# A change to a kernel

A Trainium2 kernel in raw Bass. Each change is traced through the code before it is run; then its result is given, and at the end why.

## The inputs

From the reference program:

~~~python
kernel_name = 'mk_gnn_preln_d1_gnn_r64_40eea1'
~~~

The reference program's inputs, by name, type and shape:

~~~text
x: float32 [100000, 128]
src: int32 [25000]
dst: int32 [25000]
edge_attr_64: float32 [25000, 64]
L0_gnn_msg_w1: float32 [192, 128]
L0_gnn_msg_b1: float32 [128]
L0_gnn_msg_w2: float32 [128, 128]
L0_gnn_msg_b2: float32 [128]
L0_gnn_upd_w1: float32 [256, 128]
L0_gnn_upd_b1: float32 [128]
L0_gnn_upd_w2: float32 [128, 128]
L0_gnn_upd_b2: float32 [128]
~~~

## The kernel

This version passes the check below. Parts that the changes do not touch are left out, as marked.

~~~python
import concourse.bass as bass
from concourse import mybir
from concourse.alu_op_type import AluOpType as ALU
from contextlib import ExitStack
def bass_preln_gnn(
    nc: bass.Bass,
    x: bass.AP,
    src: bass.AP,
    dst: bass.AP,
    edge_attr: bass.AP,
    msg_w1: bass.AP,
    msg_b1: bass.AP,
# ... lines 13 to 19 left out
):
    f32 = mybir.dt.float32
    bf16 = mybir.dt.bfloat16
    i32 = mybir.dt.int32
    ACT = mybir.ActivationFunctionType
    AX = mybir.AxisListType
    NODES, D = x.shape
    EDGES, DE = edge_attr.shape
    EPS = 1e-5
    P = 128
    T = 16
    GN = P * T
    C = 4
    GE = P * C
    Q = T // 4
    G = -(-NODES // GN)
    LAST = G - 1
    R = 4
    TV = 9
    AHEAD = 2
    assert 2 * DE == P and C == 4 and T == 16 and 8 < TV < 12
    assert G == -(-EDGES // GE) and LAST % R == 0
    NODE_LAST = NODES - GN
    EDGE_LAST = EDGES - GE
    CARRY_LAST = EDGE_LAST - 1 - (LAST - 1) * GE
# ... lines 45 to 50 stand in the diff
    SW = EDGES // SB
    FLAT = 4 * SW + (4 + SB) * GE + 2
    assert SW * SB == EDGES
    ctx = ExitStack()
    with ctx:
        def sb(name, shape, dt=f32):
            return ctx.enter_context(nc.sbuf_tensor(name, shape, dt))
        def ps(name):
            return ctx.enter_context(nc.psum_tensor(name, [P, 512], f32))
        def sem(name):
            return ctx.enter_context(nc.semaphore(name))
        mask_dram = nc.dram_tensor("mask_dram", [G, GE], bf16, kind="Internal").ap()
        src_sorted = nc.dram_tensor("src_sorted", [EDGES, 1], i32, kind="Internal").ap()
        dst_sorted = nc.dram_tensor("dst_sorted", [EDGES, 1], i32, kind="Internal").ap()
        erow_dram = nc.dram_tensor("erow_dram", [G * GE, D], f32, kind="Internal").ap()
        attr_sorted = nc.dram_tensor("attr_sorted", [EDGES, DE], f32, kind="Internal").ap()
        W1a = sb("W1a", [D, D])
# ... lines 68 to 77 stand in the diff
        ident = sb("ident", [P, P])
        ones = sb("ones", [P, P])
        pad = sb("pad", [1, 2])
        xin = [sb(f"xin{s}", [P, T, D]) for s in range(R)]
        y = [sb(f"y{s}", [P, T, D]) for s in range(2)]
        hT = [sb(f"hT{s}", [D, 512]) for s in range(2)]
        uT = [sb(f"uT{q}", [D, 4, P]) for q in range(Q)]
        xs = [sb(f"xs{s}", [P, C, D]) for s in range(R)]
        xd = [sb(f"xd{s}", [P, C, D]) for s in range(R)]
        ys = [sb(f"ys{s}", [P, C, D]) for s in range(2)]
# ... lines 88 to 90 left out
        run = [sb(f"run{s}", [D, GE]) for s in range(2)]
        hsT, hdT, eaT = sb("hsT", [D, GE]), sb("hdT", [D, GE]), sb("eaT", [P, 2 * P])
        zT, ueT = sb("zT", [D, GE]), sb("ueT", [D, C, P])
# ... lines 94 to 101 left out
        DEXT = FLAT - GE - 2
        dext = flat[0:G, DEXT:DEXT + GE + 2].bitcast(i32)
        d_prev, d_cur, d_next = dext[:, 0:GE], dext[:, 1:GE + 1], dext[:, 2:GE + 2]
        srow = ueT[0:G, :, :].rearrange("g c p -> g (c p)").bitcast(i32)
        gidx = sb("gidx", [G, 1], i32)
# ... lines 107 to 118 stand in the diff
        skip = sb("skip", [P, 1])
        flags = sb("flags", [1, 2], i32)
        bT = [ps("bT0"), ps("bT1")]
# ... lines 122 to 127 stand in the diff
        s_store = [sem(f"s_store{s}") for s in range(R)]
        s_keep = [sem(f"s_keep{s}") for s in range(R)]
        s_scat = [sem(f"s_scat{s}") for s in range(R)]
        s_late, s_back = sem("s_late"), sem("s_back")
        s_w, s_dext, s_srow, s_mstore = sem("s_w"), sem("s_dext"), sem("s_srow"), sem("s_mstore")
        s_fill, s_ident, s_iota = sem("s_fill"), sem("s_ident"), sem("s_iota")
        s_idc, s_bad = sem("s_idc"), sem("s_bad")
        s_sorted_keys = sem("s_sorted_keys")
        s_flag_ps, s_flag = sem("s_flag_ps"), sem("s_flag")
        s_mrow, s_idf, s_idx_ps, s_idx = sem("s_mrow"), sem("s_idf"), sem("s_idx_ps"), sem("s_idx")
        s_w2t_ps, s_w2t, s_v_ps, s_v = sem("s_w2t_ps"), sem("s_w2t"), sem("s_v_ps"), sem("s_v")
        s_ln = sem("s_ln")
        s_root = sem("s_root")
        s_tiles_stats = sem("s_tiles_stats")
        s_y = sem("s_y")
        s_ye = sem("s_ye")
        s_y2, s_y3 = sem("s_y2"), sem("s_y3")
        s_c2 = sem("s_c2")
        p_hT, p_ea, p_hs, p_hd = sem("p_hT"), sem("p_ea"), sem("p_hs"), sem("p_hd")
        p_pre, p_z, p_m, p_out, p_oute = (sem(n) for n in ("p_pre", "p_z", "p_m", "p_out", "p_oute"))
# ... lines 148 to 153 stand in the diff
        dst_blk = flat[0:G, 0:SW].bitcast(i32)
        pos_blk = flat[0:G, SW:2 * SW]
        cmp_a, cmp_b = flat[0:G, 2 * SW:3 * SW], flat[0:G, 3 * SW:4 * SW]
        base_f = 4 * SW
        own = flat[0:G, base_f:base_f + GE]
        own_b = flat[0:G, base_f + GE:base_f + 2 * GE]
# ... lines 160 to 165 stand in the diff
        def filled(i, k, slots):
            return (R // slots) * i + k // slots + 1
        def node_rows(t, base):
            return t[bass.ds(base, GN), :].rearrange("(p t) d -> p t d", t=T)
        def attr_rows(t, base):
            return t[bass.ds(base, GE), :].rearrange("(c p) d -> p c d", c=C)
        def col(v):
            return v.rearrange("(n a) -> n a", a=1)
        W_LOADS = 13 * 16
        block = ctx.enter_context(nc.Block())
        @block.sync
        def _(sp):
# ... lines 178 to 194 stand in the diff
                for b in range(SB):
                    if b:
                        sp.wait_ge(r_step, 4 * GE * b)
                    sp.dma_start(dst_blk, dst[b * SW:(b + 1) * SW].partition_broadcast(G)).then_inc(r_blk, 16)
                sp.wait_ge(r_rank, 1)
                def attr_column(c):
                    rest = edge_attr[0:LAST * GE, :].rearrange("(g n) d -> g n d", n=GE)[:, c, :]
                    sp.dma_start(attr_row[0:LAST, :], rest).then_inc(r_row, 16)
                    sp.dma_start(attr_row[LAST:G, :], edge_attr[bass.ds(c + EDGE_LAST, 1), :]).then_inc(r_row, 16)
                attr_column(0)
                with sp.Fori(1, GE) as c:
                    sp.wait_ge(r_scat, c * 48)
                    attr_column(c)
# ... lines 208 to 220 stand in the diff
            def load_edges(g, base, s):
                m = mask_dram[bass.ds(g, 1), :].rearrange("a n -> (a n)")
                sp.dma_start(mask[s][:, :], m.partition_broadcast(P)).then_inc(s_ea[s], 16)
                with sp.If(unsorted != 0):
                    sp.dma_start(ea[s][:, :, :], attr_rows(attr_sorted, base)).then_inc(s_ea[s], 16)
                with sp.If(unsorted == 0):
# ... lines 227 to 229 left out
            def keep_rows(g, s):
                sp.wait_ge(v_oute, g + 1)
                sp.dma_start(erow_dram[bass.ds(g * GE, GE), :].rearrange("(p c) d -> p c d", c=C),
                             xd[s][:, :, :]).then_inc(s_keep[s], 16)
# ... lines 234 to 262 left out
            for k in range(R):
                step(LAST // R - 1, k)
            last_step()
            for k in range(R):
                sp.wait_ge(s_keep[k], 16 * (LAST // R))
                sp.wait_ge(s_store[k], 16 * (LAST // R + Q * (k == 0)))
        @block.gpsimd
        def _(pool):
            def carry_wait(n=0):
                pool.tensor_tensor(out=pad[:, n:n + 1], in0=ident[0:1, 0:1], in1=ident[0:1, 0:1], op=ALU.add)
# ... lines 273 to 284 stand in the diff
                pool.iota(pos_blk, pattern=[[1, SW]], base=0, channel_multiplier=0,
                          allow_small_or_imprecise_dtypes=True).then_inc(r_iota, 1)
                pool.iota(own, pattern=[[1, GE]], base=0, channel_multiplier=0,
                          allow_small_or_imprecise_dtypes=True).then_inc(r_iota, 1)
                pool.wait_ge(r_rank, 1)
                pool.wait_ge(s_srow, 32)
                with pool.Fori(0, GE) as c:
                    pool.wait_ge(r_row, (c + 1) * 32)
                    pool.tensor_copy(rank_col, rank[:, bass.ds(c, 1)]).then_inc(r_col, 1)
                    pool.tensor_copy(src_col, srow[:, bass.ds(c, 1)]).then_inc(r_col, 1)
                    pool.tensor_copy(dst_col, dext[:, bass.ds(c + 1, 1)]).then_inc(r_col, 1)
                    pool.wait_ge(r_col, 3 * (c + 1))
                    carry_wait()
                    off = bass.IndirectOffsetOnAxis(rank_col, 0)
                    pool.indirect_dma_start(attr_sorted, off, attr_row, None).then_inc(r_scat, 16)
                    pool.indirect_dma_start(src_sorted, off, src_col, None).then_inc(r_scat, 16)
# ... lines 301 to 306 stand in the diff
                                            bass.IndirectOffsetOnAxis(in_idx[:, g, n, c:c + 1], 0)).then_inc(s_src[g % R], 16)
            def scatter(g, table):
# ... lines 309 to 319 stand in the diff
                    if old >= 0:
                        pool.wait_ge(s_ye, 2 * old + 1)
                    gather(0, xs[n % R], n)
                    if old >= 0:
# ... lines 324 to 329 stand in the diff
                    scatter(g - 1, row_idx)
            pool.wait_ge(v_oute, G)
            pool.wait_ge(s_store[LAST % R], 16 * (LAST // R + Q))
# ... lines 333 to 345 stand in the diff
                    pool.wait_ge(s_back, 16 * (g + 1))
                    pool.wait_ge(s_oi, g + 1)
                    carry_wait()
                    for c in range(C):
                        pool.indirect_dma_start(out, bass.IndirectOffsetOnAxis(o_idx[:, c:c + 1], 0), xd[0][:, c, :], None,
# ... lines 351 to 364 stand in the diff
                        last.then_inc(s_y3, 1)
            def norm_edges(s, r, js):
                for j in js:
                    t, tile, k = (xs[r], ys, j) if j < C else (xd[r], yd, j - C)
                    last = nc.scalar.activation(tile[s][:, k, :], t[:, k, :], ACT.Identity,
# ... lines 370 to 382 stand in the diff
                nc.scalar.activation(st_root[:, j], st_v[:, j], ACT.Sqrt).then_inc(s_root, 1)
            root(0, slice(0, T))
            act.wait_ge(s_w2t_ps, 1)
# ... lines 386 to 398 stand in the diff
            def evac_u(g, k):
                act.wait_ge(p_pre, Q * g + k + 1)
                nc.scalar.activation(uT[k][:, :, :].rearrange("d c p -> d (c p)"), bP[0][:, :], ACT.Relu,
                                     bias=c1[:, 0:1]).then_inc(a_u, 1)
            def group(i, k):
                g, s = R * i + k, k % 2
                more = not isinstance(g, int) or g < LAST
                act.wait_ge(p_hT, Q * g + 2)
                relu_scaled(hT[1][:, :], bT[1][:, :]).then_inc(a_hT, 1)
                act.wait_ge(p_ea, g + 1)
                nc.scalar.activation(eaT[:, :], bM[:, 0:2 * P], ACT.Copy).then_inc(a_ea, 1)
                act.wait_ge(p_hs, g + 1)
                relu_scaled(hsT[:, :], bT[0][:, :]).then_inc(a_hs, 1)
# ... lines 412 to 430 left out
                nc.scalar.activation(ueT[:, :, :].rearrange("d c p -> d (c p)"), run[s][:, :], ACT.Relu,
                                     bias=c1[:, 0:1]).then_inc(a_ue, 1)
                if more:
                    act.wait_ge(s_ln, LN * (g + 3))
                    norm_edges(1 - s, (k + 1) % R, range(0, C))
                evac_u(g, 3)
                if more:
                    norm_edges(1 - s, (k + 1) % R, range(C, NE))
                    act.wait_ge(p_hT, Q * g + 5)
                    relu_scaled(hT[0][:, :], bT[0][:, :]).then_inc(a_hT, 1)
                    norm_tiles(1 - s, (k + 1) % R, range(TV, T - 4))
            for g in range(G):
# ... lines 443 to 531 stand in the diff
                V_.tensor_tensor(out=st_dif[:, j], in0=st[:, j, 1], in1=st[:, j, 4], op=ALU.subtract).then_inc(s_ln, 1)
                V_.scalar_tensor_tensor(out=st_q[:, j], in0=st[:, j, 2], scalar=float(D) * EPS, in1=st[:, j, 5],
                                        op0=ALU.add, op1=ALU.add).then_inc(s_ln, 1)
                V_.tensor_tensor(out=st_sum[:, j], in0=st[:, j, 1], in1=st[:, j, 4], op=ALU.add).then_inc(s_ln, 1)
                dve.wait_ge(s_ln, n + 1)
                V_.tensor_tensor(out=st_dd[:, j], in0=st_dif[:, j], in1=st_dif[:, j], op=ALU.mult).then_inc(s_ln, 1)
                dve.wait_ge(s_ln, n + 3)
                V_.tensor_scalar(mean[s][:, j], st_sum[:, j], 0.5, None, ALU.mult).then_inc(s_ln, 1)
                dve.wait_ge(s_ln, n + 4)
                V_.scalar_tensor_tensor(out=st_v[:, j], in0=st_dd[:, j], scalar=float(D) / 4, in1=st_q[:, j],
                                        op0=ALU.mult, op1=ALU.add).then_inc(s_ln, 1)
# ... lines 543 to 568 left out
            def norm(g, r, q, start=None):
                s = r % 2
                start = 4 * q if start is None else start
                for k in range(start, min(4 * q + 4, TV)):
                    last = norm_tile(s, r, k)
                last.then_inc(s_y, 1)
            dense_tiles = slice(0, T)
            dve.wait_ge(s_x[0], 16)
            stats(0, range(T)).then_inc(s_tiles_stats, 1)
            ln_variance(0, 0, dense_tiles)
            ln_inverse(0, dense_tiles)
            ln_newton1(0, dense_tiles)
# ... lines 581 to 589 stand in the diff
            ln_variance(1, 0, edge_tiles)
            ln_inverse(1, edge_tiles)
# ... lines 592 to 624 stand in the diff
                    dve.wait_ge((s_y2, s_y3)[q - 2], g + 1)
                o = xin[r][:, 4 * q:4 * q + 4, :].rearrange("p t d -> p (t d)")
                V_.tensor_tensor(out=o, in0=bO[q % 2][:, :], in1=o, op=ALU.add).then_inc(v_out, 1)
            def group(i, k):
                g, s = R * i + k, k % 2
                more = not isinstance(g, int) or g < LAST
                if more:
                    nxt = (k + 1) % R
                    dve.wait_ge(s_x[nxt], 16 * filled(i, k + 1, R))
                    dve.wait_ge(s_ln, LN * (g + 2))
                    stats(nxt, range(T)).then_inc(s_tiles_stats, 1)
                    dve.wait_ge(s_src[nxt], 2 * C * 16 * filled(i, k + 1, R))
                    stats(nxt, range(T, NT)).then_inc(s_tiles_stats, 1)
# ... lines 638 to 655 left out
                if more:
                    ln_rstd(g + 2, 1 - s)
                    wait(dve, p_hT, Q * g)
                    dve.wait_ge(s_ln, LN * (g + 3) - 2)
                    norm_tile(1 - s, (k + 1) % R, 0)
                    ln_starts(g + 2, 1 - s, g + 1)
                    norm_tile(1 - s, (k + 1) % R, 1)
# ... lines 663 to 668 stand in the diff
                add_out(g, k % R, 2)
                if not more:
                    add_out(g, k % R, 3)
                dve.wait_ge(p_oute, g + 1)
                o = xd[k % R][:, :, :]
# ... lines 674 to 701 stand in the diff
                return last
            def quarter(s, q):
                return [y[s][:, k, :] for k in range(4 * q, 4 * q + 4)]
            def update(g, k, h):
                pe.wait_ge(a_hT, Q * g + k + 1)
# ... lines 707 to 724 stand in the diff
                pe.wait_ge(s_y, (Q - 1) * g + 2)
                wait(pe, a_hT, Q * g)
                pe.wait_ge(s_ea[s], 32 * filled(i, k, 2))
                wait(pe, v_run, g)
                transposed(bT[1], quarter(s, 1)).then_inc(p_hT, 1)
                transposed(bM, [ea[s][:, c:c + 2, :].rearrange("p c d -> p (c d)") for c in range(0, C, 2)]).then_inc(p_ea, 1)
                wait(pe, a_u, Q * g)
                update(g, 0, hT[0])
                pe.wait_ge(s_ye, 2 * g + 1)
                pe.wait_ge(a_hT, Q * g + 1)
                transposed(bT[0], [ys[s][:, c, :] for c in range(C)]).then_inc(p_hs, 1)
                pe.wait_ge(s_y, (Q - 1) * g + 3)
# ... lines 737 to 740 left out
                wait(pe, a_z, g)
                for h in range(2):
                    mm(bP[1][:, :].rearrange("d (j h p) -> d j h p", j=2, h=2)[:, :, h, :], W1b[h][:, :],
                       eaT[:, :].rearrange("d (j p) -> d j p", j=2), start=h == 0, stop=False)
                pe.wait_ge(a_hs, g + 1)
                mm(bP[1][:, :], W1a[:, :], hsT[:, :], start=False, stop=True).then_inc(p_z, 1)
                pe.wait_ge(a_u, Q * g + 1)
                update(g, 1, hT[1])
                pe.wait_ge(s_ye, 2 * g + 2)
                transposed(bT[0], [yd[s][:, c, :] for c in range(C)]).then_inc(p_hd, 1)
                wait(pe, v_out, Q * g)
# ... lines 752 to 758 stand in the diff
                pe.wait_ge(a_hd, g + 1)
# ... lines 760 to 765 stand in the diff
                output(bO[1], uT[1]).then_inc(p_out, 1)
                pe.wait_ge(v_out, Q * g + 1)
                bias(bO[0], g)
                pe.wait_ge(a_u, Q * g + 3)
                update(g, 3, hT[1])
                output(bO[0], uT[2]).then_inc(p_out, 1)
                if more:
                    pe.wait_ge(s_y, (Q - 1) * g + 4)
# ... lines 774 to 779 stand in the diff
                if more:
                    update_edges()
                pe.wait_ge(v_out, Q * g + 2)
                bias(bO[1], g)
                pe.wait_ge(a_u, Q * g + 4)
                output(bO[1], uT[3]).then_inc(p_out, 1)
# ... lines 786 to 807 left out
~~~

## The check

Each version is built for the chip and then run in the instruction-level simulator with its race detector on. The run must end, and the outputs must be finite and agree with the reference within bounds. A version can fail by a data race, a semaphore race, a deadlock, NaN or inf, wrong values, a read of memory that it has not written, or a refusal by the build. The simulator fills memory that was never written with NaN and refuses most reads of bytes that still belong to an earlier tile.

## Change 1, to the kernel above

~~~diff
--- before.py
+++ after.py
@@ -45,6 +45,8 @@
     FAR = 1 << 20
     SQD = float(D) ** 0.5
     NT = T + 2 * C
+    NB = 65
+    FIRST = 2 * AHEAD * C
     LN = 12
     NE = 6
     SB = 10
@@ -68,10 +70,10 @@
         W1b = [sb(f"W1b{h}", [P, D]) for h in range(2)]
         W2, W2T, U1b, V = sb("W2", [D, D]), sb("W2T", [D, D]), sb("U1b", [D, D]), sb("V", [D, D])
         U1a, U2 = sb("U1a", [D, D]), sb("U2", [D, D])
-        b1, b2, c1 = sb("b1", [D, 1]), sb("b2", [D, 3]), sb("c1", [D, 1])
-        c2 = sb("c2", [3, 2 * D])
-        c2_hi, c2_mid, c2_lo = (sb(n, [3, 2 * D], bf16) for n in ("c2_hi", "c2_mid", "c2_lo"))
-        c2_rest, c2_rest2, c2_sum, c2_sum2 = (sb(n, [3, 2 * D]) for n in ("c2_rest", "c2_rest2", "c2_sum", "c2_sum2"))
+        b1, b2, c1 = sb("b1", [D, 1]), sb("b2", [D, NB]), sb("c1", [D, 1])
+        c2 = sb("c2", [P, 2 * D])
+        c2_hi, c2_mid, c2_lo = (sb(n, [NB, 2 * D], bf16) for n in ("c2_hi", "c2_mid", "c2_lo"))
+        c2_rest, c2_rest2 = (sb(n, [NB, 2 * D]) for n in ("c2_rest", "c2_rest2"))
         c2_parts = sb("c2_parts", [P, 4, D], bf16)
         vb_parts = sb("vb_parts", [P, D], bf16)
         ones_b = sb("ones_b", [P, GE], bf16)
@@ -107,12 +109,14 @@
         bound = sb("bound", [G, 1])
         lastg = sb("lastg", [G, 1])
         far_flag = sb("far_flag", [G, 1])
-        sf, df, wf = hsT[0:G, :], hdT[0:G, :], zT[0:G, :]
-        same_next, bad, first = (uT[n][0:G, :, :].rearrange("g c p -> g (c p)") for n in range(1, Q))
+        dkey = hdT[0:G, :]
+        raw = run[0][0:FIRST, 0:P].bitcast(i32)
+        rawf = run[0][0:FIRST, P:2 * P]
         bad_sum = sb("bad_sum", [G, 2])
         mrow = sb("mrow", [G, GE], bf16)
         in_idx, out_idx = sb("in_idx", [P, G, 2, C], i32), sb("out_idx", [P, G, C], i32)
         starts = sb("starts", [P, G, C])
+        first_idx = sb("first_idx", [P, 2, AHEAD, C], i32)
         row_idx = sb("row_idx", [P, G, C], i32)
         o_idx = sb("o_idx", [P, C], i32)
         rank_col, src_col, dst_col = (o_idx[0:G, n:n + 1] for n in range(3))
@@ -122,6 +126,7 @@
         bP = [ps("bP0"), ps("bP1")]
         bO = [ps("bO0"), ps("bO1")]
         bM, bE = ps("bM"), ps("bE")
+        late_ps = bE[:, C * G:C * G + 1]
         s_x = [sem(f"s_x{s}") for s in range(R)]
         s_ea = [sem(f"s_ea{s}") for s in range(2)]
         s_src = [sem(f"s_src{s}") for s in range(R)]
@@ -148,6 +153,8 @@
         a_hT, a_ea, a_hs, a_hd, a_u, a_z, a_ue = (sem(n) for n in ("a_hT", "a_ea", "a_hs", "a_hd", "a_u", "a_z", "a_ue"))
         v_run, v_out, v_oute = sem("v_run"), sem("v_out"), sem("v_oute")
         v_init = sem("v_init")
+        s_raw, s_rawf, s_first_ps, s_first = sem("s_raw"), sem("s_rawf"), sem("s_first_ps"), sem("s_first")
+        s_again, s_gathered, s_zero = sem("s_again"), sem("s_gathered"), sem("s_zero")
         r_blk, r_step, r_rank, r_row, r_scat, r_dma = (sem(n) for n in ("r_blk", "r_step", "r_rank", "r_row", "r_scat", "r_dma"))
         r_iota, r_col = sem("r_iota"), sem("r_col")
         s_skip, s_oi = sem("s_skip"), sem("s_oi")
@@ -160,6 +167,7 @@
         part = flat[0:G, base_f + 2 * GE:base_f + 2 * GE + SB * GE].rearrange("p (b c) -> p b c", b=SB)
         rank = flat[0:G, base_f + (2 + SB) * GE:base_f + (3 + SB) * GE].bitcast(i32)
         attr_row = cmp_a[:, 0:DE]
+        sf, df, wf, same_next, bad, first = (part[:, n, :] for n in range(6))
         def wait(eng, s, count):
             if not (isinstance(count, int) and count <= 0):
                 eng.wait_ge(s, count)
@@ -178,17 +186,21 @@
             def load_x(base, s):
                 sp.dma_start(xin[s][:, :, :], node_rows(x, base)).then_inc(s_x[s], 16)
             def load_keys(d):
-                mid = bass.AP(tensor=d.tensor, offset=d.offset + GE - 1, ap=[[GE, LAST - 1], [1, GE + 2]])
-                sp.dma_start(dext[1:LAST, :], mid).then_inc(s_dext, 16)
+                for a, b in ((1, 33), (33, LAST)):
+                    mid = bass.AP(tensor=d.tensor, offset=d.offset + a * GE - 1, ap=[[GE, b - a], [1, GE + 2]])
+                    sp.dma_start(dext[a:b, :], mid).then_inc(s_dext, 16)
                 sp.dma_start(dext[0:1, 1:GE + 2], d[0:GE + 1].rearrange("(a n) -> a n", a=1)).then_inc(s_dext, 16)
                 sp.dma_start(dext[LAST:G, 0:GE + 1], d[EDGE_LAST - 1:EDGES].rearrange("(a n) -> a n", a=1)).then_inc(s_dext, 16)
             def load_src(v):
                 sp.dma_start(srow[0:LAST, :], v[0:LAST * GE].rearrange("(g n) -> g n", n=GE)).then_inc(s_srow, 16)
                 sp.dma_start(srow[LAST:G, :], v[EDGE_LAST:EDGES].rearrange("(g n) -> g n", n=GE)).then_inc(s_srow, 16)
+            for n, d in enumerate((src, dst)):
+                sp.dma_start(raw[n * AHEAD * C:(n + 1) * AHEAD * C, :],
+                             d[0:AHEAD * GE].rearrange("(m p) -> m p", p=P)).then_inc(s_raw, 16)
             sp.wait_ge(s_fill, 2)
             load_keys(dst)
+            load_x(0, 0)
             load_src(src)
-            load_x(0, 0)
             sp.wait_ge(s_flag, 1)
             unsorted = sp.value_load(flags[0:1, 0:1])
             with sp.If(unsorted != 0):
@@ -208,13 +220,16 @@
                 sp.wait_ge(r_scat, GE * 48)
                 load_keys(dst_sorted.rearrange("n a -> (n a)"))
                 load_src(src_sorted.rearrange("n a -> (n a)"))
-                sp.wait_ge(s_dext, 96)
+                sp.wait_ge(s_dext, 128)
                 sp.wait_ge(s_srow, 64)
-            sp.wait_ge(s_dext, 48)
+            sp.wait_ge(s_dext, 64)
             sp.wait_ge(s_srow, 32)
             sp.sem_inc(s_sorted_keys, 1)
             load_x(GN, 1)
             load_x(2 * GN, 2)
+            with sp.If(unsorted != 0):
+                sp.wait_ge(s_again, AHEAD * 2 * C * 16)
+            sp.sem_inc(s_gathered, 1)
             sp.wait_ge(s_mrow, 1)
             sp.dma_start(mask_dram, mrow[:, :]).then_inc(s_mstore, 16)
             sp.wait_ge(s_mstore, 16)
@@ -273,12 +288,40 @@
             pool.memset(dext[:, 0:1], -1).then_inc(s_fill, 1)
             pool.memset(dext[:, GE + 1:GE + 2], FAR).then_inc(s_fill, 1)
             pool.iota(gidx[:, :], pattern=[[0, 1]], base=0, channel_multiplier=1).then_inc(s_iota, 1)
+            pool.memset(b2[:, :], 0.0).then_inc(s_zero, 1)
             pool.memset(ident[:, :], 0.0).then_inc(s_ident, 1)
             pool.memset(ones[:, :], 1.0).then_inc(s_ident, 1)
             pool.wait_ge(s_ident, 2)
             pool.affine_select(out=ident[:, :], in_=ident[:, :], compare_op=ALU.not_equal, fill=1.0,
                                base=0, pattern=[[-1, P]], channel_multiplier=1).then_inc(s_ident, 1)
             pool.wait_ge(s_ident, 3)
+            def first_gather(g):
+                for n, t in enumerate((xs[g], xd[g])):
+                    for c in range(C):
+                        pool.indirect_dma_start(t[:, c, :], None, x,
+                                                bass.IndirectOffsetOnAxis(first_idx[:, n, g, c:c + 1], 0)).then_inc(s_src[g], 16)
+            def split_biases():
+                pool.wait_ge(s_w, W_LOADS)
+                pool.wait_ge(s_v, 2)
+                pool.wait_ge(v_init, 6)
+                pool.tensor_copy(c2_hi[:, :], c2[0:NB, :]).then_inc(s_c2, 1)
+                pool.wait_ge(s_c2, 1)
+                pool.tensor_tensor(out=c2_rest[:, :], in0=c2[0:NB, :], in1=c2_hi[:, :], op=ALU.subtract).then_inc(s_c2, 1)
+                pool.wait_ge(s_c2, 2)
+                pool.tensor_copy(c2_mid[:, :], c2_rest[:, :]).then_inc(s_c2, 1)
+                pool.wait_ge(s_c2, 3)
+                pool.tensor_tensor(out=c2_rest2[:, :], in0=c2_rest[:, :], in1=c2_mid[:, :], op=ALU.subtract).then_inc(s_c2, 1)
+                pool.wait_ge(s_c2, 4)
+                pool.tensor_copy(c2_lo[:, :], c2_rest2[:, :]).then_inc(s_c2, 1)
+                pool.wait_ge(s_c2, 5)
+                for row, t in ((0, c2_hi), (32, c2_mid), (64, c2_lo)):
+                    pool.tensor_copy(vb_parts[row:row + 1, :], t[row:row + 1, D:2 * D]).then_inc(s_c2, 1)
+                    pool.tensor_copy(c2_parts[row:row + 1, :, :], t[row:row + 1, 0:D].rearrange("p (a d) -> p a d", a=1)
+                                     .to_broadcast([1, 4, D])).then_inc(s_c2, 1)
+            pool.wait_ge(s_first, 1)
+            first_gather(0)
+            split_biases()
+            first_gather(1)
             pool.wait_ge(s_flag, 1)
             unsorted = pool.value_load(flags[0:1, 0:1])
             with pool.If(unsorted != 0):
@@ -301,6 +344,13 @@
                     pool.indirect_dma_start(dst_sorted, off, dst_col, None).then_inc(r_scat, 16)
                     pool.wait_ge(r_scat, (c + 1) * 48)
                     carry_wait(1)
+                pool.wait_ge(s_idx, 3)
+                for g in range(AHEAD):
+                    pool.wait_ge(s_src[g], 2 * C * 16)
+                    for n, t in enumerate((xs[g], xd[g])):
+                        for c in range(C):
+                            pool.indirect_dma_start(t[:, c, :], None, x,
+                                                    bass.IndirectOffsetOnAxis(in_idx[:, g, n, c:c + 1], 0)).then_inc(s_again, 16)
             def gather(n, t, g):
                 for c in range(C):
                     pool.indirect_dma_start(t[:, c, :], None, x,
@@ -309,11 +359,7 @@
                 for c in range(C):
                     pool.indirect_dma_start(out, bass.IndirectOffsetOnAxis(table[:, g, c:c + 1], 0), xd[g % R][:, c, :], None,
                                             bounds_check=NODES - 1, oob_is_err=False).then_inc(s_scat[g % R], 16)
-            pool.wait_ge(s_idx, 2)
-            for g in range(AHEAD):
-                gather(0, xs[g % R], g)
-                gather(1, xd[g % R], g)
-            pool.wait_ge(s_idx, 5)
+            pool.wait_ge(s_idx, 3)
             for g in range(G):
                 n, old = g + AHEAD, g + AHEAD - R
                 if n < G:
@@ -324,6 +370,10 @@
                         pool.wait_ge(s_scat[n % R], 16 * C * (old // R + 1))
                         pool.wait_ge(s_keep[n % R], 16 * (old // R + 1))
                     gather(1, xd[n % R], n)
+                if g == 1:
+                    pool.wait_ge(s_idx, 5)
+                    pool.wait_ge(s_flag, 2)
+                    late = pool.value_load(flags[0:1, 1:2])
                 if g > 0:
                     pool.wait_ge(v_oute, g)
                     pool.wait_ge(s_store[(g - 1) % R], 16 * ((g - 1) // R + 1))
@@ -333,13 +383,10 @@
             for k in range(R):
                 pool.wait_ge(s_scat[k], 16 * C * (LAST // R))
             scatter(LAST, out_idx)
-            for k in range(R):
-                pool.wait_ge(s_scat[k], 16 * C * (LAST // R + (k == 0)))
-            pool.wait_ge(s_flag, 2)
-            late = pool.value_load(flags[0:1, 1:2])
             with pool.If(late != 0):
                 for k in range(R):
                     pool.wait_ge(s_keep[k], 16 * (LAST // R))
+                    pool.wait_ge(s_scat[k], 16 * C * (LAST // R + (k == 0)))
                 with pool.Fori(0, LAST) as g:
                     pool.tensor_copy(o_idx[:, :], out_idx[:, g, :]).then_inc(s_oi, 1)
                     pool.dma_start(xd[0][:, :, :], erow_dram[bass.ds(g * GE, GE), :].rearrange("(p c) d -> p c d", c=C)).then_inc(s_back, 16)
@@ -351,14 +398,18 @@
                                                 bounds_check=NODES - 1, oob_is_err=False).then_inc(s_late, 16)
                     pool.wait_ge(s_late, 16 * C * (g + 1))
                     carry_wait(1)
+            for k in range(R):
+                pool.wait_ge(s_scat[k], 16 * C * (LAST // R + (k == 0)))
         @block.scalar
         def _(act):
             def relu_scaled(o, i):
                 return nc.scalar.activation(o, i, ACT.Relu, scale=SQD)
-            def norm_tiles(s, r, js):
+            def norm_tiles(s, r, js, first=False):
                 for j in js:
                     last = nc.scalar.activation(y[s][:, j, :], xin[r][:, j, :], ACT.Identity,
                                                 scale=rstd[s][:, j:j + 1], bias=shift[s][:, j:j + 1])
+                    if first and j in (3, 7, TV - 1):
+                        last.then_inc(s_y, 1)
                     if j == 3 * T // 4 - 1:
                         last.then_inc(s_y2, 1)
                     if j == T - 1:
@@ -370,13 +421,12 @@
                                                 scale=rstd[s][:, T + j:T + j + 1], bias=shift[s][:, T + j:T + j + 1])
                     if k == C - 1:
                         last.then_inc(s_ye, 1)
-            act.wait_ge(s_dext, 48)
-            act.wait_ge(v_init, 4)
-            for t, v in ((W2[:, :], msg_w2), (U1b[:, :], upd_w1[D:2 * D, :]), (b2[:, 0:1], col(msg_b2)), (b2[:, 1:2], col(msg_b2)),
-                         (b2[:, 2:3], col(msg_b2)), (b1[:, :], col(msg_b1)), (c1[:, :], col(upd_b1)),
+            act.wait_ge(s_zero, 1)
+            act.wait_ge(v_init, 2)
+            for t, v in ((W2[:, :], msg_w2), (U1b[:, :], upd_w1[D:2 * D, :]), (b2[:, 0:1], col(msg_b2)), (b2[:, 32:33], col(msg_b2)),
+                         (b2[:, 64:65], col(msg_b2)), (U1a[:, :], upd_w1[0:D, :]), (c1[:, :], col(upd_b1)),
                          (W1a[:, :], msg_w1[0:D, :]), (W1b[0][0:DE, :], msg_w1[D:D + DE, :]), (W1b[1][DE:P, :], msg_w1[D:D + DE, :]),
-                         (U1a[:, :], upd_w1[0:D, :]), (U2[:, :], upd_w2),
-                         (c2[:, 0:D], upd_b2.partition_broadcast(3))):
+                         (b1[:, :], col(msg_b1)), (U2[:, :], upd_w2), (c2[:, 0:D], upd_b2.partition_broadcast(P))):
                 act.dma_start(t, v).then_inc(s_w, 16)
             def root(chain, j=slice(0, NT)):
                 act.wait_ge(s_ln, LN * chain + 6)
@@ -386,13 +436,14 @@
             nc.scalar.activation(W2T[:, :], bM[:, 0:D], ACT.Copy).then_inc(s_w2t, 1)
             act.wait_ge(s_v_ps, 1)
             nc.scalar.activation(V[:, :], bE[:, 0:D], ACT.Copy).then_inc(s_v, 1)
-            nc.scalar.activation(c2[:, D:2 * D], bE[0:3, D:2 * D], ACT.Copy).then_inc(s_v, 1)
+            nc.scalar.activation(c2[0:NB, D:2 * D], bE[0:NB, D:2 * D], ACT.Copy).then_inc(s_v, 1)
             act.wait_ge(s_v, 2)
             act.wait_ge(s_w, W_LOADS)
+            act.wait_ge(s_ln, LN)
+            norm_tiles(0, 0, range(0, T // 2), True)
             act.wait_ge(p_hT, 1)
             relu_scaled(hT[0][:, :], bT[0][:, :]).then_inc(a_hT, 1)
-            act.wait_ge(s_ln, LN)
-            norm_tiles(0, 0, range(TV, T - 4))
+            norm_tiles(0, 0, range(T // 2, T - 4), True)
             root(1, slice(T, NT))
             act.wait_ge(s_ln, 2 * LN)
             norm_edges(0, 0, range(NE))
@@ -443,89 +494,29 @@
                 group(g // R, g % R)
         @block.vector
         def _(dve):
-            nc.vector.memset(run[1][:, :], 0.0).then_inc(v_init, 1)
-            nc.vector.memset(ones_b[:, :], 1.0).then_inc(v_init, 1)
             for h in range(2):
                 nc.vector.memset(W1b[h][:, :], 0.0).then_inc(v_init, 1)
+            nc.vector.memset(ones_b[:, :], 1.0).then_inc(v_init, 1)
+            nc.vector.memset(vb_parts[:, :], 0.0).then_inc(v_init, 1)
+            dve.wait_ge(s_raw, 32)
+            nc.vector.tensor_copy(rawf, raw).then_inc(s_rawf, 1)
             nc.vector.memset(c2_parts[:, :, :], 0.0).then_inc(v_init, 1)
-            nc.vector.memset(vb_parts[:, :], 0.0).then_inc(v_init, 1)
+            dve.wait_ge(s_first_ps, 1)
+            nc.vector.tensor_copy(first_idx[:, :, :, :].rearrange("p n g c -> p (n g c)"), bT[1][:, 0:FIRST]).then_inc(s_first, 1)
+            nc.vector.memset(run[1][:, :], 0.0).then_inc(v_init, 1)
             def stats(r, js):
                 for j in js:
                     t, k = (xin[r], j) if j < T else (xs[r], j - T) if j < T + C else (xd[r], j - T - C)
                     last = nc.vector.bn_stats(st[:, j, :], t[:, k, :])
                 return last
-            dve.wait_ge(s_dext, 48)
+            dve.wait_ge(s_dext, 64)
             dve.wait_ge(s_fill, 2)
             nc.vector.tensor_tensor(out=bad, in0=d_cur, in1=d_next, op=ALU.is_gt).then_inc(s_idc, 1)
             dve.wait_ge(s_idc, 1)
             nc.vector.reduce_sum(bad_sum[:, 0:1], bad, axis=AX.X).then_inc(s_bad, 1)
             dve.wait_ge(s_flag_ps, 1)
             nc.vector.tensor_copy(flags[0:1, 0:1], bE[0:1, 0:1]).then_inc(s_flag, 1)
-            dve.wait_ge(s_flag, 1)
-            unsorted = dve.value_load(flags[0:1, 0:1])
-            with dve.If(unsorted != 0):
-                dve.wait_ge(r_iota, 2)
-                dve.wait_ge(s_iota, 1)
-                nc.vector.tensor_copy(df[:, :], d_cur).then_inc(r_dma, 1)
-                nc.vector.tensor_scalar(bound[:, :], gidx[:, :], float(GE), float(EDGE_LAST), ALU.mult, ALU.min).then_inc(r_dma, 1)
-                dve.wait_ge(r_dma, 2)
-                nc.vector.tensor_scalar(own, own, bound[:, 0:1], None, ALU.add).then_inc(r_dma, 1)
-                dve.wait_ge(r_dma, 3)
-                for b in range(SB):
-                    dve.wait_ge(r_blk, 16 * (b + 1))
-                    nc.vector.tensor_scalar(own_b, own, float(b * SW), None, ALU.subtract).then_inc(r_dma, 1)
-                    dve.wait_ge(r_dma, b + 4)
-                    def count_column(c):
-                        n = c * 4 + b * 4 * GE
-                        wait(dve, r_step, n)
-                        nc.vector.tensor_scalar(cmp_a, dst_blk, df[:, bass.ds(c, 1)], 32768.0, ALU.subtract, ALU.mult).then_inc(r_step, 1)
-                        dve.wait_ge(r_step, n + 1)
-                        nc.vector.scalar_tensor_tensor(out=cmp_b, in0=cmp_a, scalar=own_b[:, bass.ds(c, 1)], in1=pos_blk,
-                                                       op0=ALU.subtract, op1=ALU.add).then_inc(r_step, 1)
-                        dve.wait_ge(r_step, n + 2)
-                        nc.vector.tensor_scalar(cmp_a, cmp_b, 0.0, None, ALU.is_lt).then_inc(r_step, 1)
-                        dve.wait_ge(r_step, n + 3)
-                        nc.vector.reduce_sum(part[:, b, bass.ds(c, 1)], cmp_a, axis=AX.X).then_inc(r_step, 1)
-                    count_column(0)
-                    with dve.Fori(1, GE) as c:
-                        count_column(c)
-                    dve.wait_ge(r_step, (b + 1) * 4 * GE)
-                nc.vector.reduce_sum(own_b, part.rearrange("p b c -> p c b"), axis=AX.X).then_inc(r_dma, 1)
-                dve.wait_ge(r_dma, SB + 4)
-                nc.vector.tensor_copy(rank, own_b).then_inc(r_rank, 1)
-            dve.wait_ge(s_sorted_keys, 1)
-            dve.wait_ge(s_iota, 1)
             V_ = nc.vector
-            V_.tensor_copy(sf[:, :], srow[:, :]).then_inc(s_idf, 1)
-            V_.tensor_copy(df[:, :], d_cur).then_inc(s_idf, 1)
-            V_.tensor_tensor(out=same_next, in0=d_cur, in1=d_next, op=ALU.is_equal).then_inc(s_idc, 1)
-            V_.tensor_tensor(out=mrow[:, :], in0=d_cur, in1=d_prev, op=ALU.is_equal).then_inc(s_mrow, 1)
-            def index_table(n, t, bank):
-                dve.wait_ge(s_idx_ps, n + 1)
-                V_.tensor_copy(t.rearrange("p g c -> p c g"),
-                               bank[:, 0:C * G].rearrange("p (c g) -> p c g", c=C)).then_inc(s_idx, 1)
-            index_table(0, in_idx[:, :, 0, :], bT[0])
-            index_table(1, in_idx[:, :, 1, :], bT[1])
-            V_.tensor_scalar(bound[:, :], gidx[:, :], float(GN), float(GN), ALU.mult, ALU.add).then_inc(s_idc, 1)
-            V_.tensor_scalar(lastg[:, :], gidx[:, :], float(LAST), float(FAR), ALU.is_equal, ALU.mult).then_inc(s_idc, 1)
-            dve.wait_ge(s_idc, 4)
-            V_.tensor_scalar(bound[:, :], bound[:, :], float(NODE_LAST), lastg[:, 0:1], ALU.min, ALU.add).then_inc(s_idc, 1)
-            dve.wait_ge(s_idf, 2)
-            V_.scalar_tensor_tensor(out=wf[:, :], in0=same_next, scalar=float(FAR), in1=df[:, :],
-                                    op0=ALU.mult, op1=ALU.add).then_inc(s_idf, 1)
-            V_.tensor_tensor(out=first, in0=d_cur, in1=d_prev, op=ALU.not_equal).then_inc(s_idf, 1)
-            dve.wait_ge(s_idc, 5)
-            V_.tensor_scalar(bad, df[:, :], bound[:, 0:1], None, ALU.is_ge).then_inc(s_idc, 1)
-            dve.wait_ge(s_idc, 6)
-            V_.reduce_sum(bad_sum[:, 1:2], bad, axis=AX.X).then_inc(s_bad, 1)
-            index_table(2, out_idx[:, :, :], bP[0])
-            index_table(3, starts[:, :, :], bP[1])
-            dve.wait_ge(s_flag_ps, 2)
-            V_.tensor_copy(flags[0:1, 1:2], bO[1][0:1, 0:1]).then_inc(s_flag, 1)
-            V_.tensor_scalar(skip[:, :], bO[1][:, 0:1], 1.0, float(FAR), ALU.min, ALU.mult).then_inc(s_skip, 1)
-            dve.wait_ge(s_skip, 1)
-            V_.tensor_scalar(row_idx[:, :, :].rearrange("p g c -> p c g"),
-                             bP[0][:, 0:C * G].rearrange("p (c g) -> p c g", c=C), skip[:, 0:1], None, ALU.add).then_inc(s_idx, 1)
             def ln_variance(chain, s, j=slice(0, NT)):
                 n = LN * chain
                 dve.wait_ge(s_tiles_stats, 1 if j.stop == T else 2 * chain)
@@ -581,9 +572,52 @@
             ln_newton2(0, dense_tiles)
             ln_rstd(0, 0, dense_tiles, 2)
             ln_shift(0, 0, dense_tiles)
-            dve.wait_ge(s_ln, LN - 1)
-            for q in range(Q - 1):
-                norm(0, 0, q)
+            dve.wait_ge(s_flag, 1)
+            unsorted = dve.value_load(flags[0:1, 0:1])
+            with dve.If(unsorted != 0):
+                dve.wait_ge(r_iota, 2)
+                dve.wait_ge(s_iota, 1)
+                nc.vector.tensor_copy(dkey, d_cur).then_inc(r_dma, 1)
+                nc.vector.tensor_scalar(bound[:, :], gidx[:, :], float(GE), float(EDGE_LAST), ALU.mult, ALU.min).then_inc(r_dma, 1)
+                dve.wait_ge(r_dma, 2)
+                nc.vector.tensor_scalar(own, own, bound[:, 0:1], None, ALU.add).then_inc(r_dma, 1)
+                dve.wait_ge(r_dma, 3)
+                for b in range(SB):
+                    dve.wait_ge(r_blk, 16 * (b + 1))
+                    nc.vector.tensor_scalar(own_b, own, float(b * SW), None, ALU.subtract).then_inc(r_dma, 1)
+                    dve.wait_ge(r_dma, b + 4)
+                    def count_column(c):
+                        n = c * 4 + b * 4 * GE
+                        wait(dve, r_step, n)
+                        nc.vector.tensor_scalar(cmp_a, dst_blk, dkey[:, bass.ds(c, 1)], 32768.0, ALU.subtract, ALU.mult).then_inc(r_step, 1)
+                        dve.wait_ge(r_step, n + 1)
+                        nc.vector.scalar_tensor_tensor(out=cmp_b, in0=cmp_a, scalar=own_b[:, bass.ds(c, 1)], in1=pos_blk,
+                                                       op0=ALU.subtract, op1=ALU.add).then_inc(r_step, 1)
+                        dve.wait_ge(r_step, n + 2)
+                        nc.vector.tensor_scalar(cmp_a, cmp_b, 0.0, None, ALU.is_lt).then_inc(r_step, 1)
+                        dve.wait_ge(r_step, n + 3)
+                        nc.vector.reduce_sum(part[:, b, bass.ds(c, 1)], cmp_a, axis=AX.X).then_inc(r_step, 1)
+                    count_column(0)
+                    with dve.Fori(1, GE) as c:
+                        count_column(c)
+                    dve.wait_ge(r_step, (b + 1) * 4 * GE)
+                nc.vector.reduce_sum(own_b, part.rearrange("p b c -> p c b"), axis=AX.X).then_inc(r_dma, 1)
+                dve.wait_ge(r_dma, SB + 4)
+                nc.vector.tensor_copy(rank, own_b).then_inc(r_rank, 1)
+            dve.wait_ge(s_sorted_keys, 1)
+            dve.wait_ge(s_iota, 1)
+            def index_table(n, t, bank):
+                dve.wait_ge(s_idx_ps, n + 1)
+                V_.tensor_copy(t.rearrange("p g c -> p c g"),
+                               bank[:, 0:C * G].rearrange("p (c g) -> p c g", c=C)).then_inc(s_idx, 1)
+            V_.tensor_tensor(out=first, in0=d_cur, in1=d_prev, op=ALU.not_equal).then_inc(s_idf, 1)
+            V_.tensor_copy(sf, srow[:, :]).then_inc(s_idf, 1)
+            V_.tensor_copy(df, d_cur).then_inc(s_idf, 1)
+            V_.tensor_tensor(out=mrow[:, :], in0=d_cur, in1=d_prev, op=ALU.is_equal).then_inc(s_mrow, 1)
+            index_table(0, starts[:, :, :], bM)
+            index_table(1, in_idx[:, :, 0, :], bO[0])
+            index_table(2, in_idx[:, :, 1, :], bO[1])
+            dve.wait_ge(s_gathered, 1)
             dve.wait_ge(s_src[0], 2 * C * 16)
             edge_tiles = slice(T, NT)
             stats(0, range(T, NT)).then_inc(s_tiles_stats, 1)
@@ -592,33 +626,29 @@
             ln_newton1(1, edge_tiles)
             ln_newton2(1, edge_tiles)
             ln_rstd(1, 0, edge_tiles)
-            dve.wait_ge(s_idx, 4)
+            dve.wait_ge(s_idx, 1)
             ln_starts(1, 0, 0)
             ln_shift(1, 0, edge_tiles)
-            dve.wait_ge(s_w, W_LOADS)
-            dve.wait_ge(s_v, 2)
-            dve.wait_ge(s_ident, 2)
-            V_.tensor_copy(c2_hi[:, :], c2[:, :]).then_inc(s_c2, 1)
-            dve.wait_ge(s_c2, 1)
-            V_.tensor_tensor(out=c2_rest[:, :], in0=c2[:, :], in1=c2_hi[:, :], op=ALU.subtract).then_inc(s_c2, 1)
-            dve.wait_ge(s_c2, 2)
-            V_.tensor_copy(c2_mid[:, :], c2_rest[:, :]).then_inc(s_c2, 1)
-            dve.wait_ge(s_c2, 3)
-            V_.tensor_tensor(out=c2_rest2[:, :], in0=c2_rest[:, :], in1=c2_mid[:, :], op=ALU.subtract).then_inc(s_c2, 1)
-            dve.wait_ge(s_c2, 4)
-            V_.tensor_copy(c2_lo[:, :], c2_rest2[:, :]).then_inc(s_c2, 1)
-            dve.wait_ge(s_ident, 3)
-            V_.tensor_scalar(c2_sum[:, :], c2_hi[:, :], ident[0:3, 0:1], None, ALU.mult).then_inc(s_c2, 1)
-            dve.wait_ge(s_c2, 6)
-            V_.scalar_tensor_tensor(out=c2_sum2[:, :], in0=c2_mid[:, :], scalar=ident[0:3, 1:2], in1=c2_sum[:, :],
-                                    op0=ALU.mult, op1=ALU.add).then_inc(s_c2, 1)
-            dve.wait_ge(s_c2, 7)
-            dve.wait_ge(v_init, 6)
-            for n in range(5):
-                t, half = (vb_parts[0:3, :], slice(D, 2 * D)) if n == 4 else (c2_parts[0:3, n, :], slice(0, D))
-                last = V_.scalar_tensor_tensor(out=t, in0=c2_lo[:, half], scalar=ident[0:3, 2:3],
-                                               in1=c2_sum2[:, half], op0=ALU.mult, op1=ALU.add)
-            last.then_inc(s_c2, 1)
+            V_.tensor_tensor(out=same_next, in0=d_cur, in1=d_next, op=ALU.is_equal).then_inc(s_idc, 1)
+            V_.tensor_scalar(bound[:, :], gidx[:, :], float(GN), float(GN), ALU.mult, ALU.add).then_inc(s_idc, 1)
+            V_.tensor_scalar(lastg[:, :], gidx[:, :], float(LAST), float(FAR), ALU.is_equal, ALU.mult).then_inc(s_idc, 1)
+            dve.wait_ge(s_idc, 4)
+            V_.tensor_scalar(bound[:, :], bound[:, :], float(NODE_LAST), lastg[:, 0:1], ALU.min, ALU.add).then_inc(s_idc, 1)
+            dve.wait_ge(s_idf, 3)
+            V_.scalar_tensor_tensor(out=wf, in0=same_next, scalar=float(FAR), in1=df,
+                                    op0=ALU.mult, op1=ALU.add).then_inc(s_idf, 1)
+            dve.wait_ge(s_idc, 5)
+            V_.tensor_scalar(bad, df, bound[:, 0:1], None, ALU.is_ge).then_inc(s_idc, 1)
+            dve.wait_ge(s_idc, 6)
+            V_.reduce_sum(bad_sum[:, 1:2], bad, axis=AX.X).then_inc(s_bad, 1)
+            def scatter_tables():
+                index_table(3, out_idx[:, :, :], bE)
+                dve.wait_ge(s_flag_ps, 2)
+                V_.tensor_copy(flags[0:1, 1:2], late_ps[0:1, :]).then_inc(s_flag, 1)
+                V_.tensor_scalar(skip[:, :], late_ps, 1.0, float(FAR), ALU.min, ALU.mult).then_inc(s_skip, 1)
+                dve.wait_ge(s_skip, 1)
+                V_.tensor_scalar(row_idx[:, :, :].rearrange("p g c -> p c g"),
+                                 bE[:, 0:C * G].rearrange("p (c g) -> p c g", c=C), skip[:, 0:1], None, ALU.add).then_inc(s_idx, 1)
             def add_out(g, r, q):
                 dve.wait_ge(p_out, Q * g + q + 1)
                 if q >= 2:
@@ -663,6 +693,8 @@
                     ln_shift(g + 2, 1 - s)
                     norm(g + 1, (k + 1) % R, 0, 2)
                 add_out(g, k % R, 1)
+                if g == 0:
+                    scatter_tables()
                 if more:
                     norm(g + 1, (k + 1) % R, 1)
                     norm(g + 1, (k + 1) % R, 2)
@@ -674,28 +706,28 @@
                 V_.tensor_tensor(out=o, in0=bE[:, :].rearrange("p (c d) -> p c d", c=C), in1=o, op=ALU.add).then_inc(v_oute, 1)
                 if more:
                     add_out(g, k % R, 3)
-            dve.wait_ge(v_init, 1)
+            dve.wait_ge(v_init, 6)
             for g in range(G):
                 group(g // R, g % R)
         @block.tensor
         def _(pe):
             mm = nc.tensor.matmul
             pe.wait_ge(s_ident, 3)
+            pe.wait_ge(s_rawf, 1)
+            nc.tensor.transpose(bT[1][:, 0:FIRST], rawf, ident[0:FIRST, 0:FIRST]).then_inc(s_first_ps, 1)
             pe.wait_ge(s_bad, 1)
             mm(bE[0:1, 0:1], bad_sum[:, 0:1], ones[0:G, 0:1], start=True, stop=True).then_inc(s_flag_ps, 1)
-            for n, (t, bank) in enumerate(((sf, bT[0]), (df, bT[1]), (wf, bP[0]), (first, bP[1]))):
-                pe.wait_ge(s_idf, n + 1)
-                for c in range(C):
-                    last = nc.tensor.transpose(bank[:, c * G:(c + 1) * G], t[:, c * P:(c + 1) * P], ident[0:G, 0:G])
-                last.then_inc(s_idx_ps, 1)
-            pe.wait_ge(s_bad, 2)
-            mm(bO[1][:, 0:1], ones[0:G, :], bad_sum[:, 1:2], start=True, stop=True).then_inc(s_flag_ps, 1)
             pe.wait_ge(s_w, W_LOADS)
             nc.tensor.transpose(bM[:, 0:D], W2[:, :], ident[:, :]).then_inc(s_w2t_ps, 1)
             pe.wait_ge(s_w2t, 1)
             pe.wait_ge(s_flag, 1)
             mm(bE[:, 0:D], W2T[:, :], U1b[:, :], start=True, stop=True)
-            mm(bE[0:3, D:2 * D], b2[:, :], U1b[:, :], start=True, stop=True).then_inc(s_v_ps, 1)
+            mm(bE[0:NB, D:2 * D], b2[:, :], U1b[:, :], start=True, stop=True).then_inc(s_v_ps, 1)
+            def index_columns(n, t, bank):
+                pe.wait_ge(s_idf, n + 1)
+                for c in range(C):
+                    last = nc.tensor.transpose(bank[:, c * G:(c + 1) * G], t[:, c * P:(c + 1) * P], ident[0:G, 0:G])
+                last.then_inc(s_idx_ps, 1)
             def transposed(bank, tiles):
                 for k, t in enumerate(tiles):
                     last = nc.tensor.transpose(bank[:, k * P:(k + 1) * P], t, ident[:, :])
@@ -707,18 +739,21 @@
                 mm(bP[0][:, :], U1a[:, :], h[:, :], start=True, stop=True).then_inc(p_pre, 1)
             def bias(bank, g):
                 if isinstance(g, int) and g == 0:
-                    pe.wait_ge(s_c2, 8)
-                    pe.wait_ge(v_init, 2)
+                    pe.wait_ge(s_c2, 11)
+                    pe.wait_ge(v_init, 3)
                 mm(bank[:, :], ones_b[:, 0:P], c2_parts[:, :, :].rearrange("n a d -> n (a d)"), start=True, stop=False)
             def output(bank, u):
                 for c in range(4):
                     last = mm(bank[:, c * D:(c + 1) * D], u[:, c, :], U2[:, :], start=False, stop=c == 3)
                 return last
-            pe.wait_ge(s_idx, 5)
             pe.wait_ge(s_y, 1)
             transposed(bT[0], quarter(0, 0)).then_inc(p_hT, 1)
+            index_columns(0, first, bM)
+            index_columns(1, sf, bO[0])
+            index_columns(2, df, bO[1])
+            pe.wait_ge(s_first, 1)
             pe.wait_ge(s_v, 2)
-            pe.wait_ge(s_flag, 2)
+            pe.wait_ge(s_idx, 3)
             def group(i, k):
                 g, s = R * i + k, k % 2
                 more = not isinstance(g, int) or g < LAST
@@ -752,7 +787,7 @@
                 bias(bO[0], g)
                 output(bO[0], uT[0]).then_inc(p_out, 1)
                 if isinstance(g, int) and g == 0:
-                    pe.wait_ge(s_c2, 8)
+                    pe.wait_ge(s_c2, 11)
                 mm(bM[:, :], vb_parts[:, :], ones_b[:, :], start=True, stop=False)
                 pe.wait_ge(a_z, g + 1)
                 mm(bM[:, :], V[:, :], zT[:, :], start=False, stop=False)
@@ -760,6 +795,10 @@
                 mm(bM[:, :], U1a[:, :], hdT[:, :], start=False, stop=True).then_inc(p_m, 1)
                 pe.wait_ge(a_u, Q * g + 2)
                 update(g, 2, hT[0])
+                if g == 0:
+                    index_columns(3, wf, bE)
+                    pe.wait_ge(s_bad, 2)
+                    mm(late_ps, ones[0:G, :], bad_sum[:, 1:2], start=True, stop=True).then_inc(s_flag_ps, 1)
                 pe.wait_ge(s_y3, g + 1)
                 transposed(bT[1], quarter(s, 3)).then_inc(p_hT, 1)
                 bias(bO[1], g)
@@ -774,6 +813,8 @@
                     transposed(bT[0], quarter(1 - s, 0)).then_inc(p_hT, 1)
                 def update_edges():
                     wait(pe, v_oute, g)
+                    if g == 0:
+                        pe.wait_ge(s_idx, 5)
                     bias(bE, g)
                     pe.wait_ge(a_ue, g + 1)
                     output(bE, ueT).then_inc(p_oute, 1)
~~~

### Trace

1. The hunks in order.
   - Constants: NB=65, FIRST=16.
   - SBUF: b2 [D,65], c2 [P,2D], c2_hi/mid/lo/rest/rest2 with 65 rows; c2_sum tiles dropped.
   - `sf..first` move from hsT/hdT/zT/uT into `part[:, n, :]`; new dkey=hdT, raw/rawf in run[0], first_idx.
   - late_ps = one column of bE. Seven new semaphores.
   - Sync: load_keys in four DMAs (s_dext 64/128), raw loads, load_x(0,0) moved, s_gathered.
   - Pool: b2 memset, first_gather, split_biases, regather into s_again, `late` loaded at g==1, final scatter waits moved.
   - Scalar: start waits, load order, y[0] tiles 0..11.
   - Vector: memset order, early index copy, chain 0 before the sort, tables reordered, scatter_tables.
   - Tensor: early transpose, index columns in bM/bO/bE, late sum in group 0.

2. Early index path. Two DMAs put 8 rows each of 128 indices in `raw`, inc s_raw 16 each; Vector waits 32, which is both in full. `rawf` is then written, s_rawf 1; the PE waits s_ident 3 and s_rawf 1 and transposes [16,128] into bT[1][:,0:16]. Vector waits s_first_ps and converts. Column n*8+g*4+c goes to first_idx[p,n,g,c], edge g*512+c*128+p. The ordinary table transposes `t[:, c*P:(c+1)*P]`, the same edge. Pool waits `s_first, 1` before reading. run[0] is next written in the groups, behind Vector's wait on s_first_ps; bT[1] is rewritten only after PE's `pe.wait_ge(s_first, 1)`. Closed.

3. Key loads. 1..32, 33..LAST-1, row 0 and row LAST: four DMAs, 64. Each mid offset is a*GE-1, matching the old formula at a=1. Vector and Sync wait 64; the reload waits 128. The Trainium skill says only the full DMA count means landed, and these are full totals. Closed.

4. v_init order: W1b twice (2), ones_b (3), vb_parts (4), c2_parts (5), run[1] (6). Scalar's loads need W1b zeroed (2) and b2 zeroed (s_zero). PE `v_init, 3` covers ones_b; Pool 6 covers both part tiles. The list has 13 loads, matching W_LOADS: W2, U1b, three b2, U1a, c1, W1a, two W1b, b1, U2, c2.

5. Biases. Does every row summed by the PE hold the intended value? b2 columns 0, 32, 64 hold msg_b2, the rest zero, so bE[0:65,D:2D] has the V bias in rows 0, 32, 64. M=65 starts at partition 0, N=128: within one bank. Scalar copies 65 rows, s_v 2. Pool waits s_w 208, s_v 2, then makes hi, rest, mid, rest2, lo with a semaphore wait between each. Six one-row copies start at partitions 0, 32, 64 with equal source and destination row, operands in SBUF only. s_c2 reaches 5+6=11, and both PE waits say 11. Other rows stay zero, so the ones matmul adds hi+mid+lo.

6. Start-up deadlock? Pool in split_biases waits for Scalar's s_v, which needs PE's W2 transpose, s_bad and s_flag, and Scalar's own root(0), which needs Vector's chain 0 on xin[0]. Vector reaches that after s_first_ps, s_dext 64 and s_flag_ps 1; none need Pool past first fills and ident. Scalar then waits s_ln 12 and norms tiles 0..7 before `p_hT, 1`; the PE's first transpose needs s_y 1, given at tile 3. The PE next waits s_idf 1, from Vector after s_sorted_keys. No cycle.

7. s_y. Scalar increments at j=3, 7, 8: three, as Vector's removed `norm(0,0,q)` gave; s_y2 at j=11 still. Can Vector's group-1 increments meet PE waits meant for Scalar's? Vector's norm waits `s_ln, LN * (g + 3) - 2`=34, which lies past chain 2's root, and Scalar runs that root after tiles 0..11 on a strict FIFO queue. add_out overwrites xin[0] only after p_out, itself behind a_u, and tiles 8..11 behind s_y2. Closed.

8. Vector counts. s_idf: first 1, sf 2, df 3, wf 4; index_columns(n) waits n+1 with tables first, sf, df, wf. s_idx: starts 1, in 2 and 3, out 4, row 5. ln_starts waits 1, Pool 3 then 5. s_idc: bad 1, same_next 2, bound 3, lastg 4, bound 5, bad 6. `wf` and the second `bad` wait s_idf 3 for df. Everything agrees.

9. `part` as home for six rows. In the unsorted path part is read by the reduce into own_b, waited by r_dma, before Vector's later writes. The first `bad` is consumed before flags are set. PE's group-0 read of wf comes later; flat's declaration is left out, and no printed line rewrites wf's row of part after Vector makes wf.

10. Banks. bM: Scalar's read ends with s_w2t, waited; `first` columns go there, and Vector's reads of bM, bO[0], bO[1] finish by s_idx 3, which the PE waits before its groups. bE: Scalar's V reads end with s_v 2, waited. In group 0 the PE writes wf columns, incs s_idx_ps to 4, then writes late_ps in the same bank. Does Vector's index_table(3) read bE meanwhile, since it waits only s_idx_ps 4? scatter_tables follows `add_out(g, k % R, 1)`, which waits p_out 2; that comes from `output(bO[1], uT[1])`, issued after the late matmul, and the Trainium skill states matmuls complete in program order. So late_ps has landed. Its start flag clears bits, not data. The next bE write, bias, waits s_idx 5, after Vector's last bE read.

11. Group-0 deadlock? PE's wf step needs s_idf 4 and s_bad 2, both before Vector's groups. Vector's scatter_tables needs only finished PE work. PE's wait on s_idx 5 in update_edges comes after p_out 2 and 3. Before add_out(1) Vector needs s_src[1] 128, from first_gather(1), issued before Pool's flag wait. Pool at g=1 has already issued the gathers for slots 2 and 3. Its wait on 5 is met.

12. Regather. If unsorted, Pool waits s_idx 3 and s_src[g] 128, then 16 DMAs give s_again 256 = AHEAD*2*C*16. Sync then incs s_gathered, and Vector waits it after its index tables, so s_idx 3 is not held up. If sorted, Sync incs at once and Vector waits s_src[0] 128, one group's eight DMAs.

13. Tail. The scatter-count wait now sits inside the late branch before xd[0] is overwritten, and again at the end. `late` is read after s_flag 2. b2 and first_idx add under 1 KiB while c2_sum/c2_sum2 leave: no growth worth summing.

14. Weighing: the riskiest new access is late_ps written in bE beside Vector's table read, closed by p_out 2 in add_out. Next is the 65-row bias split, closed by the count of 11. The left-out flat declaration and group lines remain the doubt. A pass is the forecast.

Verdict before the run: it passes the check (chance of passing: 80 in 100).

### Result

The version failed with a data race.

~~~text
RaceCondition: Serialization hazard (Pool instruction with Q7 core 2 reading SBUF partitions 32-47 then Pool instruction with Q7 core 0 reading SBUF partitions 32-47): the earlier instruction completes at semaphore $106 >= 128 and engine Pool has only waited for $106 >= 0 when the current instruction issues; two Q7 cores both reading, or both writing, the same 16 SBUF partitions at the same time can corrupt data and hang the Pool engine (seen on trn2 hardware). Make the Pool engine wait for the earlier instruction's completion before it issues the current one.
Earlier instruction:
I-571 :  PL DMACopy out=[dt.float32@xd0_set+384:[[512, 128], [1, 128]]] in=[dt.float32@in_x_dram_set:[[128, 100000], [1, 128]], dt.int32@first_idx_set+11:[[16, 128], [1, 1]], R[Pool_last_index_569]] queue=qPoolDynamic mode=Copy oob_is_err=True cce_op=AluOpType.bypass single_packet=False ant_dge_precooked=False  update:S[s_src0]+=16
Current instruction:
I-587 :  PL TensorCopy out=[dt.bfloat16@vb_parts_set+4096:[[128, 1], [1, 128]]] in=[dt.bfloat16@c2_mid_set+8320:[[256, 1], [1, 128]]]  update:S[s_c2]++1
~~~

## Trying a fix

The message pairs two Pool instructions. I-571 is the last DMA of `first_gather(0)`: element 11 of `first_idx` is n=1, g=0, c=3, and core 2 reads its partitions 32-47. I-587 is the `vb_parts` copy of `c2_mid` row 32; a Pool compute operand counts its cores from its start partition, so core 0 reads there. Eight gathers of 16 bring `s_src[0]` to 128, which Pool never awaits in `split_biases`. The change set this off with its copies at rows 32 and 64. Before them Pool must await 128. The reverse order has the same slip: `first_gather(1)` follows the copies with only `s_c2` 5 awaited, so 11 is needed. Pool's opening writes on `s_fill`, `s_iota` and `s_zero` have no Pool wait on those semaphores, but Pool's wait on `s_ident` 3, raised by a later Pool instruction, already covers them; waits on them are added all the same. Waiting around the copies keeps the new bias split.

~~~diff
--- before.py
+++ after.py
@@ -315,4 +315,8 @@
                 pool.tensor_copy(c2_lo[:, :], c2_rest2[:, :]).then_inc(s_c2, 1)
                 pool.wait_ge(s_c2, 5)
+                pool.wait_ge(s_fill, 2)
+                pool.wait_ge(s_iota, 1)
+                pool.wait_ge(s_zero, 1)
+                pool.wait_ge(s_src[0], 2 * C * 16)
                 for row, t in ((0, c2_hi), (32, c2_mid), (64, c2_lo)):
                     pool.tensor_copy(vb_parts[row:row + 1, :], t[row:row + 1, D:2 * D]).then_inc(s_c2, 1)
@@ -322,4 +326,5 @@
             first_gather(0)
             split_biases()
+            pool.wait_ge(s_c2, 11)
             first_gather(1)
             pool.wait_ge(s_flag, 1)
~~~

The gathers finish before core 0 touches partitions 32 or 64, and the copies finish before `first_gather(1)` lets cores 2 and 4 read there. All awaited increments come from instructions Pool has already issued, so no cycle arises; five plus six increments give 11. No count or space changes. The remaining risk is a different race hidden in the rewritten start-up or in left-out lines, which Pool's stop at this point kept from view. Chance of passing: 77 in 100.

The patched version passed the check.

The run confirms that the reported race is gone; it was not made on a chip. The patch cures it, giving up overlap: the row copies wait for the first gather, `first_gather(1)` for the copies. No run tested the `s_c2` 11 wait alone, nor those on `s_fill`, `s_iota` and `s_zero`, whose writes no message names.

## Why change 1 failed

The deciding rule is that Pool compute counts its cores from the operand's start partition, so a copy that starts at 32 or 64 puts core 0 on partitions that another core serves in a full-height access. The core numbers in the message show it; the Trainium skill's GPSIMD page adds that consecutive Pool instructions are no barrier between cores. Before the change Vector built these parts. The message says that this kind of hazard was seen on trn2 hardware; this pair was not run on a chip.

The trace in hindsight. Step 5 went wrong. It passed "Six one-row copies start at partitions 0, 32, 64 with equal source and destination row, operands in SBUF only" and checked operands, the count of 11 and data order. It assumed that a Pool copy may follow anything on Pool once its own inputs are ready.

No step set the copies beside `first_gather(0)`, printed directly before `split_biases()`. The first printed Pool wait for those gathers, `pool.wait_ge(s_src[g], 2 * C * 16)`, lies in the unsorted branch, long after the copies. A list of Pool's waits against the start partitions of its instructions would have shown the overlap.

The same list shows the reverse exposure, copies followed by `first_gather(1)` with `s_c2` awaited only to 5. No run reported it; the patched version closes it with the wait for 11.

Step 14 called the bias split closed by the count of 11. That count is what the PE waits for and orders nothing on Pool, so the forecast of a pass was false.

To carry over. When compute starting at a partition other than 0 is added on Pool, check that Pool has waited for the completion of every earlier Pool instruction, gathers included, in which a different core reads the same 16 partitions that the new instruction reads, or writes the same 16 that it writes. Check the instructions issued after it in the same way.
